# Value projection moved into the attention stage, two shared PSUM banks for projections and transposes, four-deep layernorm staging and a reordered prologue

A Trainium2 kernel in raw Bass, reviewed for correctness before it was run.

## The reference

~~~python
import numpy as np
import jax
import jax.numpy as jnp
def _softmax(x, axis=-1):
    return jax.nn.softmax(x, axis=axis)
def _gelu(x):
    return jax.nn.gelu(x, approximate=True)
def _silu(x):
    return jax.nn.silu(x)
def _sigmoid(x):
    return jax.nn.sigmoid(x)
def _layernorm(x, axis=-1, eps=1e-05):
    m = jnp.mean(x, axis=axis, keepdims=True)
    v = jnp.var(x, axis=axis, keepdims=True)
    return (x - m) / jnp.sqrt(v + eps)
def _scatter_add(tgt, idx, src, axis=0):
    return tgt.at[idx].add(src)
def _segment_sum(src, seg, n):
    return jax.ops.segment_sum(src, seg, n)
kernel_name = 'mk_adj_preln_d1_adj_r2_2ffb13'
def setup_inputs(seed: int=0):
    np.random.seed(seed)
    _w = jnp.asarray
    def _rec_inputs():
        import jax
        import jax.numpy as jnp
        _gk = jax.random.key(seed)
        x = -0.0001538 + 1 * jax.random.normal(jax.random.fold_in(_gk, 1), (64, 128, 384), jnp.float32)
        _a = jax.random.bernoulli(jax.random.fold_in(_gk, 2), 0.125, (64, 128, 128))
        _af = _a.astype(jnp.float32)
        _af = _af * jax.random.uniform(jax.random.fold_in(_gk, 3), (64, 128, 128), jnp.float32, 0.05, 0.999992)
        adj = _af
        return (x, adj)
    x, adj = _rec_inputs()
    def _L0_gnn_setup():
        import jax, jax.numpy as jnp
        import numpy as np
        B, N, D, H = (8, 512, 384, 12)
        HD = D // H
        def _split_heads(x):
            b, n, _ = x.shape
            return x.reshape(b, n, H, HD).transpose(0, 2, 1, 3)
        key = jax.random.key(seed)
        ks = jax.random.split(key, 10)
        input_graph = jax.random.normal(ks[0], (B, N, D), dtype=jnp.float32)
        u = jax.random.uniform(ks[1], (B, N, N), dtype=jnp.float32)
        keep = jax.random.uniform(ks[2], (B, N, N)) < 0.15
        adj = jnp.where(keep, u, 0.0)
        s = 1.0 / np.sqrt(D)
        Wq = jax.random.normal(ks[3], (D, D), dtype=jnp.float32) * s
        bq = jnp.zeros((D,), dtype=jnp.float32)
        Wk = jax.random.normal(ks[4], (D, D), dtype=jnp.float32) * s
        bk = jnp.zeros((D,), dtype=jnp.float32)
        Wv = jax.random.normal(ks[5], (D, D), dtype=jnp.float32) * s
        bv = jnp.zeros((D,), dtype=jnp.float32)
        beta = jnp.asarray(0.1, dtype=jnp.float32)
        return {'input_graph': input_graph, 'adj': adj, 'Wq': Wq, 'bq': bq, 'Wk': Wk, 'bk': bk, 'Wv': Wv, 'bv': bv, 'beta': beta}
    _L0_gnn_all = _L0_gnn_setup()
    _L0_gnn_in = {k: v for k, v in _L0_gnn_all.items() if k in ('Wq', 'bq', 'Wk', 'bk', 'Wv', 'bv', 'beta')}
    del _L0_gnn_all
    return {'x': x, 'adj': adj, 'L0_gnn_Wq': _L0_gnn_in['Wq'], 'L0_gnn_bq': _L0_gnn_in['bq'], 'L0_gnn_Wk': _L0_gnn_in['Wk'], 'L0_gnn_bk': _L0_gnn_in['bk'], 'L0_gnn_Wv': _L0_gnn_in['Wv'], 'L0_gnn_bv': _L0_gnn_in['bv'], 'L0_gnn_beta': _L0_gnn_in['beta']}
def reference(x, adj, L0_gnn_Wq, L0_gnn_bq, L0_gnn_Wk, L0_gnn_bk, L0_gnn_Wv, L0_gnn_bv, L0_gnn_beta):
    import jax
    import jax.numpy as jnp
    def _L0_gnn_ref(input_graph, adj, Wq, bq, Wk, bk, Wv, bv, beta):
        import jax, jax.numpy as jnp
        import numpy as np
        B, N, D, H = (8, 512, 384, 12)
        HD = D // H
        def _split_heads(x):
            b, n, _ = x.shape
            return x.reshape(b, n, H, HD).transpose(0, 2, 1, 3)
        q = _split_heads(input_graph @ Wq + bq)
        k = _split_heads(input_graph @ Wk + bk)
        v = _split_heads(input_graph @ Wv + bv)
        scores = jnp.einsum('bhqd,bhkd->bhqk', q, k) / jnp.sqrt(jnp.asarray(HD, input_graph.dtype))
        adj_e = adj[:, None, :, :]
        scores = scores + beta * adj_e
        scores = jnp.where(adj_e > 0, scores, jnp.asarray(-9000000000000000.0, scores.dtype))
        probs = jax.nn.softmax(scores, axis=-1)
        out = jnp.einsum('bhqk,bhkd->bhqd', probs, v)
        return out.transpose(0, 2, 1, 3).reshape(input_graph.shape[0], input_graph.shape[1], D)
    h = jnp.maximum(_layernorm(x, axis=-1), 0.0)
    x = x + _L0_gnn_ref(h, adj, L0_gnn_Wq, L0_gnn_bq, L0_gnn_Wk, L0_gnn_bk, L0_gnn_Wv, L0_gnn_bv, L0_gnn_beta)
    return x
_drawn_inputs = setup_inputs
def setup_inputs(seed=0):
    import zlib
    import numpy as np
    out = dict(_drawn_inputs(seed))
    spreads = {'L0_gnn_bq': (0.0, 0.8), 'L0_gnn_bk': (0.0, 0.8), 'L0_gnn_bv': (0.0, 0.1)}
    factors = {}
    for name, (base, spread) in spreads.items():
        noise = np.random.default_rng([zlib.crc32(name.encode()), seed]).standard_normal(out[name].shape)
        drawn = base * np.exp(spread * noise) if base else spread * noise
        out[name] = jnp.asarray(drawn.astype(out[name].dtype))
    for name, factor in factors.items():
        out[name] = (out[name] * factor).astype(out[name].dtype)
    return out
~~~

## The kernel before

This version passed the check below.

~~~python
from contextlib import ExitStack
import concourse.bass as bass
from concourse import mybir
F32 = mybir.dt.float32
F32R = mybir.dt.float32r
ALU = mybir.AluOpType
ACT = mybir.ActivationFunctionType
AX = mybir.AxisListType
HEADS = 12
GROUP = 4
EPS = 1e-5
MASKED = -9.0e15
RING = 4
QK_UNITS = 6
UNIT_A = [0, 2, 4, 5]
UNIT_B = [1, 3]
def gnn_attention(nc, x, adj, wq, bq, wk, bk, wv, bv, beta, out):
    B, N, D = x.shape
    HD = D // HEADS
    P = 128
    KC = D // P
    HC = P // HD
    NG = B // GROUP
    SCALE = float(HD) ** -0.5
    assert N == P and D % P == 0 and P % HD == 0 and KC == 3 and HC == 4 and NG == 16
    FIRST_LOOP, LAST_LOOP = 2, NG - 3
    x_v = x.rearrange("(g s) t d -> t g s d", s=GROUP)
    adj_v = adj.rearrange("(g s) q k -> q g s k", s=GROUP)
    with ExitStack() as ctx:
        def sb(name, shape, dt=F32):
            return ctx.enter_context(nc.sbuf_tensor(name, shape, dt))
        def pb(name, shape):
            return ctx.enter_context(nc.psum_tensor(name, shape, F32))
        def sem(name):
            return ctx.enter_context(nc.semaphore(name))
        w_raw = sb("w_raw", [P, KC, 3 * D])
        w_hi = sb("w_hi", [P, KC, 3 * D], F32R)
        w_lo = sb("w_lo", [P, KC, 3 * D], F32R)
        ident = sb("ident", [P, P])
        bq_raw = sb("bq_raw", [P, KC])
        bq_scaled = sb("bq_scaled", [P, KC])
        bk_col = sb("bk_col", [P, KC])
        bv_rows = sb("bv_rows", [P, D])
        beta_col = sb("beta_col", [P, 1])
        minus_half = sb("minus_half", [P, 1])
        eps_col = sb("eps_col", [P, 1])
        x_ring = sb("x_ring", [P, RING * GROUP * D])
        bn6 = sb("bn6", [P, 2, 6])
        meanvar = sb("meanvar", [P, 2, 2])
        var_eps = sb("var_eps", [P, 2])
        rstd = sb("rstd", [P, 2])
        xhat = sb("xhat", [P, 2, D])
        h_hi = [sb(f"h_hi{i}", [P, KC, GROUP * N], F32R) for i in range(2)]
        h_lo = [sb(f"h_lo{i}", [P, KC, GROUP * N], F32R) for i in range(2)]
        qk = [sb(f"qk{i}", [P, QK_UNITS, GROUP * N]) for i in range(2)]
        v = [sb(f"v{i}", [P, GROUP, D]) for i in range(2)]
        adj_in = [sb(f"adj_in{i}", [P, GROUP, N]) for i in range(2)]
        mask_term = sb("mask_term", [P, GROUP, N])
        bias = [sb(f"bias{i}", [P, GROUP, N]) for i in range(2)]
        probs = sb("probs", [P, 2, HC, KC, N])
        negmax = sb("negmax", [P, 2, HEADS])
        rowsum = sb("rowsum", [P, 2, HEADS])
        rinv = sb("rinv", [P, HEADS])
        probsT = sb("probsT", [P, KC, HC * N])
        outT = sb("outT", [P, D])
        y = sb("y", [P, 2, D])
        S_ps = pb("S_ps", [P, HC, 512])
        PT_ps = pb("PT_ps", [P, 2, 512])
        QK_ps = pb("QK_ps", [P, 512])
        G_ps = pb("G_ps", [P, 512])
        outT_ps = S_ps[:, 0, 0:D]
        out_ps = PT_ps[:, 1, 0:D]
        w_loaded, const_loaded = sem("w_loaded"), sem("const_loaded")
        ident_zeroed, ident_ready = sem("ident_zeroed"), sem("ident_ready")
        consts_set = sem("consts_set")
        w_hi_ready, w_lo_ready = sem("w_hi_ready"), sem("w_lo_ready")
        bq_ready = sem("bq_ready")
        x_loaded = [sem(f"x_loaded{i}") for i in range(2)]
        adj_loaded = [sem(f"adj_loaded{i}") for i in range(2)]
        bn6_ready, stats_ready, eps_added, rstd_ready = sem("bn6_ready"), sem("stats_ready"), sem("eps_added"), sem("rstd_ready")
        xhat_ready, hT_in_psum = sem("xhat_ready"), sem("hT_in_psum")
        h_hi_stored, h_lo_stored = sem("h_hi_stored"), sem("h_lo_stored")
        v_in_psum, v_stored = sem("v_in_psum"), sem("v_stored")
        qk_in_psum, qk_stored = sem("qk_in_psum"), sem("qk_stored")
        mask_ready, bias_ready = sem("mask_ready"), sem("bias_ready")
        scores_in_psum, masked, negmax_ready = sem("scores_in_psum"), sem("masked"), sem("negmax_ready")
        probs_ready = [sem(f"probs_ready{m}") for m in range(KC)]
        pT_in_psum = [sem(f"pT_in_psum{m}") for m in range(KC)]
        pT_stored = [sem(f"pT_stored{m}") for m in range(KC)]
        pv_done = [sem(f"pv_done{m}") for m in range(KC)]
        outT_stored, out_in_psum = sem("outT_stored"), sem("out_in_psum")
        rinv_ready, normalised, y_ready = sem("rinv_ready"), sem("normalised"), sem("y_ready")
        out_written = [sem(f"out_written{i}") for i in range(2)]
        class Slot:
            def __init__(self, i, off, s):
                self.i, self.off, self.s = i, off, s
                self.static = isinstance(i, int)
                n = 2 * i + off if self.static else FIRST_LOOP
                self.T = -1 <= n <= NG - 2
                self.P = 0 <= n <= NG - 1
                self.A = 1 <= n <= NG
                self.O = 0 <= 4 * (n - 1) + s - 1 < B
                self.par = off % 2
                self.t = self.count(1)
                self.p = self.count(0)
                self.a = self.count(-1)
                self.o = self.a - 1
                if self.static and not self.T:
                    self.t = B
                if self.static and not self.P:
                    self.p = B if n >= NG else 0
                if self.static and n > NG:
                    self.a = B
            def count(self, d):
                return 8 * self.i + (4 * (self.off + d) + self.s)
            def groups(self, d):
                return 2 * self.i + (self.off + d)
            def pairs(self, d):
                return self.i + ((self.off + d) // 2 + 1)
            def units(self, u):
                return 12 * self.i + (QK_UNITS * self.off + u)
            def ring(self, d, s=0):
                half, low = (self.off + d) // 2, (self.off + d) % 2
                return ((self.i + half) % (RING // 2)) * (2 * GROUP * D) + (low * GROUP + s) * D
        def started(count):
            return not isinstance(count, int) or count > 0
        def slots(eng, body):
            for n in range(-1, FIRST_LOOP):
                for s in range(GROUP):
                    body(Slot(n // 2, n % 2, s))
            with eng.Fori(FIRST_LOOP // 2, (LAST_LOOP + 1) // 2) as i:
                for off in range(2):
                    for s in range(GROUP):
                        body(Slot(i, off, s))
            for n in range(LAST_LOOP + 1, NG + 1):
                for s in range(GROUP):
                    body(Slot(n // 2, n % 2, s))
            body(Slot((NG + 1) // 2, (NG + 1) % 2, 0))
        block = ctx.enter_context(nc.Block())
        @block.sync
        def _(sp):
            sp.dma_start(x_ring[:, 0:GROUP * D].rearrange("p (s d) -> p s d", s=GROUP), x_v[:, 0, :, :]).then_inc(x_loaded[0], 16)
            for c, w in enumerate((wq, wk, wv)):
                sp.dma_start(w_raw[:, :, c * D:(c + 1) * D], w.rearrange("(k p) n -> p k n", p=P)).then_inc(w_loaded, 16)
            with nc.allow_non_contiguous_dma(reason="bias columns, once"):
                sp.dma_start(bq_raw[:, :], bq.rearrange("(m p) -> p m", p=P)).then_inc(const_loaded, 16)
                sp.dma_start(bk_col[:, :], bk.rearrange("(m p) -> p m", p=P)).then_inc(const_loaded, 16)
            sp.dma_start(bv_rows[:, :], bv.rearrange("(a n) -> a n", a=1).broadcast_to([P, D])).then_inc(const_loaded, 16)
            sp.dma_start(beta_col[:, :], beta.rearrange("(a n) -> a n", a=1).broadcast_to([P, 1])).then_inc(const_loaded, 16)
            def slot(z):
                if z.O:
                    sp.wait_ge(y_ready, z.o + 1)
                    sp.dma_start(out[bass.ds(z.o, 1), :, :].rearrange("b t d -> t (b d)"),
                                 y[:, (z.s - 1) % 2, :]).then_inc(out_written[(z.s - 1) % 2], 16)
                if z.T and z.s == 0:
                    if started(z.groups(0)):
                        sp.wait_ge(bias_ready, z.groups(0))
                    sp.dma_start(adj_in[(z.par + 1) % 2][:, :, :],
                                 adj_v[:, bass.ds(z.groups(1), 1), :, :].rearrange("q g s k -> q (g s) k")).then_inc(adj_loaded[(z.par + 1) % 2], 16)
                    if not (z.static and z.groups(2) >= NG):
                        if started(z.count(-1)):
                            sp.wait_ge(y_ready, z.count(-1))
                        sp.dma_start(x_ring[:, bass.ds(z.ring(2), GROUP * D)].rearrange("p (s d) -> p s d", s=GROUP),
                                     x_v[:, bass.ds(z.groups(2), 1), :, :].rearrange("t g s d -> t (g s) d")).then_inc(x_loaded[z.par], 16)
            slots(sp, slot)
            for q in out_written:
                sp.wait_ge(q, 16 * B // 2)
        @block.gpsimd
        def _(pool):
            nc.gpsimd.memset(minus_half[:, :], -0.5).then_inc(consts_set, 1)
            nc.gpsimd.memset(eps_col[:, :], EPS).then_inc(consts_set, 1)
            nc.gpsimd.memset(ident[:, :], 0.0).then_inc(ident_zeroed, 1)
            pool.wait_ge(ident_zeroed, 1)
            nc.gpsimd.affine_select(out=ident[:, :], in_=ident[:, :], compare_op=ALU.not_equal, fill=1.0, base=0,
                                    pattern=[[-1, P]], channel_multiplier=1).then_inc(ident_ready, 1)
            pool.wait_ge(consts_set, 2)
            def slot(z):
                e = z.s % 2
                if z.T:
                    pool.wait_ge(stats_ready, z.t + 1)
                    nc.gpsimd.tensor_tensor(var_eps[:, e:e + 1], meanvar[:, e, 1:2], eps_col[:, :], ALU.add).then_inc(eps_added, 1)
                    pool.wait_ge(eps_added, z.t + 1)
                    if started(z.t - 1):
                        pool.wait_ge(xhat_ready, z.t - 1)
                    nc.gpsimd.tensor_tensor(rstd[:, e:e + 1], var_eps[:, e:e + 1], minus_half[:, :], ALU.pow).then_inc(rstd_ready, 1)
                if z.O:
                    e = (z.s - 1) % 2
                    xs = x_ring[:, bass.ds(z.ring(-1, z.s - 1) if z.s else z.ring(-2, GROUP - 1), D)]
                    pool.wait_ge(normalised, z.o + 1)
                    nc.gpsimd.tensor_tensor(y[:, e, :], y[:, e, :], xs, ALU.add).then_inc(y_ready, 1)
            slots(pool, slot)
        @block.scalar
        def _(act):
            act.wait_ge(w_loaded, 48)
            for c in range(3):
                nc.scalar.copy(w_hi[:, :, c * D:(c + 1) * D], w_raw[:, :, c * D:(c + 1) * D]).then_inc(w_hi_ready, 1)
            act.wait_ge(const_loaded, 64)
            nc.scalar.mul(bq_scaled[:, :], bq_raw[:, :], SCALE).then_inc(bq_ready, 1)
            act.wait_ge(bq_ready, 1)
            def store_probsT(z, m):
                act.wait_ge(pT_in_psum[m], z.o + 1)
                if started(z.o):
                    act.wait_ge(pv_done[m], z.o)
                nc.scalar.copy(probsT[:, m, :], PT_ps[:, m % 2, :]).then_inc(pT_stored[m], 1)
            def store_qk(z, u):
                act.wait_ge(qk_in_psum, z.units(u + 1))
                if started(z.count(-1) - z.s):
                    act.wait_ge(scores_in_psum, z.count(-1) - z.s)
                if u < KC:
                    nc.scalar.activation(qk[z.par][:, u, :], QK_ps[:, :], ACT.Identity, bias=bq_scaled[:, u:u + 1],
                                         scale=SCALE).then_inc(qk_stored, 1)
                else:
                    nc.scalar.activation(qk[z.par][:, u, :], QK_ps[:, :], ACT.Identity,
                                         bias=bk_col[:, u - KC:u - KC + 1]).then_inc(qk_stored, 1)
            def exponentials(z, m):
                e = z.s % 2
                if m == 0:
                    act.wait_ge(negmax_ready, z.a + 1)
                    if started(z.a - 1):
                        act.wait_ge(rinv_ready, z.a - 1)
                for j in range(HC):
                    s = probs[:, e, j, m, :]
                    last = nc.scalar.activation(s, s, ACT.Exp, bias=negmax[:, e, j * KC + m:j * KC + m + 1],
                                                accum_out=rowsum[:, e, m * HC + j:m * HC + j + 1])
                last.then_inc(probs_ready[m], 1)
            def slot(z):
                if z.O:
                    for m in range(KC):
                        store_probsT(z, m)
                if z.A:
                    exponentials(z, 0)
                if z.P:
                    store_qk(z, UNIT_A[z.s])
                if z.T:
                    act.wait_ge(hT_in_psum, z.t + 1)
                    nc.scalar.activation(h_hi[(z.par + 1) % 2][:, :, z.s * N:(z.s + 1) * N],
                                         G_ps[:, 0:D].rearrange("p (k t) -> p k t", k=KC), ACT.Relu).then_inc(h_hi_stored, 1)
                if z.A:
                    exponentials(z, 1)
                if z.A:
                    exponentials(z, 2)
                if z.P and z.s < 2:
                    store_qk(z, UNIT_B[z.s])
            slots(act, slot)
        @block.vector
        def _(dve):
            for c in range(3):
                dve.wait_ge(w_hi_ready, c + 1)
                ws = slice(c * D, (c + 1) * D)
                nc.vector.tensor_tensor(w_lo[:, :, ws], w_raw[:, :, ws], w_hi[:, :, ws].bitcast(F32), ALU.subtract).then_inc(w_lo_ready, 1)
            dve.wait_ge(const_loaded, 64)
            def slot(z):
                e, eo = z.s % 2, (z.s - 1) % 2
                if z.T:
                    xs = x_ring[:, bass.ds(z.ring(1, z.s), D)]
                    if z.s == 0:
                        dve.wait_ge(x_loaded[(z.par + 1) % 2], 16 * z.pairs(1))
                    nc.vector.bn_stats(bn6[:, e, :], xs).then_inc(bn6_ready, 1)
                    dve.wait_ge(bn6_ready, 1).then_inc(bn6_ready, -1)
                    nc.vector.bn_aggr(meanvar[:, e, :], bn6[:, e, :]).then_inc(stats_ready, 1)
                if z.A:
                    dve.wait_ge(scores_in_psum, z.a + 1)
                    if z.s == 0:
                        dve.wait_ge(bias_ready, z.groups(0))
                    if started(z.a - 1):
                        dve.wait_ge(pT_in_psum[2], z.a - 1)
                    nc.vector.tensor_tensor(probs[:, e, :, :, :], S_ps[:, :, 0:KC * N].rearrange("p j (m k) -> p j m k", m=KC),
                                            bias[(z.par + 1) % 2][:, z.s, :].unsqueeze(1).unsqueeze(1).broadcast_to([P, HC, KC, N]),
                                            ALU.add).then_inc(masked, 1)
                    dve.wait_ge(masked, z.a + 1)
                    nc.vector.tensor_reduce(negmax[:, e, :], probs[:, e, :, :, :].rearrange("p j m k -> p (j m) k"), axis=AX.X,
                                            op=ALU.max, negate=True).then_inc(negmax_ready, 1)
                if z.P:
                    dve.wait_ge(v_in_psum, z.p + 1)
                    if started(z.count(-2) + 1):
                        dve.wait_ge(pv_done[2], z.count(-2) + 1)
                    nc.vector.tensor_tensor(v[z.par][:, z.s, :], G_ps[:, 0:D], bv_rows[:, :], ALU.add).then_inc(v_stored, 1)
                if z.T:
                    dve.wait_ge(rstd_ready, z.t + 1)
                    if started(z.t - 1):
                        dve.wait_ge(hT_in_psum, z.t - 1)
                    nc.vector.tensor_scalar(xhat[:, e, :], xs, meanvar[:, e, 0:1], rstd[:, e:e + 1], ALU.subtract, ALU.mult).then_inc(xhat_ready, 1)
                if z.O:
                    dve.wait_ge(pv_done[2], z.o + 1)
                    if started(z.o):
                        dve.wait_ge(out_in_psum, z.o)
                    nc.vector.tensor_copy(outT[:, :], outT_ps).then_inc(outT_stored, 1)
                    dve.wait_ge(probs_ready[2], z.o + 1)
                    if started(z.o):
                        dve.wait_ge(normalised, z.o)
                    nc.vector.reciprocal(rinv[:, :], rowsum[:, eo, :]).then_inc(rinv_ready, 1)
                    dve.wait_ge(rinv_ready, z.o + 1)
                    dve.wait_ge(out_in_psum, z.o + 1)
                    if z.s == 0:
                        done = 4 * z.i + (2 * (z.off - 1) - 1)
                    else:
                        done = 4 * z.i + (2 * (z.off - 1) + (z.s - 1) // 2)
                    if started(done):
                        dve.wait_ge(out_written[eo], 16 * done)
                    nc.vector.tensor_tensor(y[:, eo, :].rearrange("p (h d) -> p h d", d=HD), out_ps.rearrange("p (h d) -> p h d", d=HD),
                                            rinv[:, :].unsqueeze(2).broadcast_to([P, HEADS, HD]), ALU.mult).then_inc(normalised, 1)
                if z.T:
                    hs = slice(z.s * N, (z.s + 1) * N)
                    dve.wait_ge(h_hi_stored, z.t + 1)
                    nc.vector.scalar_tensor_tensor(out=h_lo[(z.par + 1) % 2][:, :, hs], in0=G_ps[:, 0:D].rearrange("p (k t) -> p k t", k=KC),
                                                   scalar=0.0, in1=h_hi[(z.par + 1) % 2][:, :, hs].bitcast(F32),
                                                   op0=ALU.max, op1=ALU.subtract).then_inc(h_lo_stored, 1)
                if z.P and z.s == GROUP - 1:
                    dve.wait_ge(adj_loaded[z.par], 16 * z.pairs(0))
                    if started(z.groups(0)):
                        dve.wait_ge(bias_ready, z.groups(0))
                    nc.vector.tensor_scalar(mask_term[:, :, :], adj_in[z.par][:, :, :], 0.0, MASKED, ALU.is_le, ALU.mult).then_inc(mask_ready, 1)
                    dve.wait_ge(mask_ready, z.groups(1))
                    if started(z.count(-1) - z.s):
                        dve.wait_ge(masked, z.count(-1) - z.s)
                    nc.vector.scalar_tensor_tensor(out=bias[z.par][:, :, :], in0=adj_in[z.par][:, :, :], scalar=beta_col[:, 0:1],
                                                   in1=mask_term[:, :, :], op0=ALU.mult, op1=ALU.add).then_inc(bias_ready, 1)
            slots(dve, slot)
        @block.tensor
        def _(pe):
            pe.wait_ge(ident_ready, 1)
            def terms(z, k, cols, rows):
                hi, lo = h_hi[z.par], h_lo[z.par]
                return ((w_hi[:, k, cols], hi[:, k, rows]), (w_lo[:, k, cols], hi[:, k, rows]), (w_hi[:, k, cols], lo[:, k, rows]))
            def qk_matmuls(z, u, part):
                pairs = [t for k in range(KC) for t in terms(z, k, slice(u * P, (u + 1) * P), slice(0, GROUP * N))]
                if part[0] == 0:
                    if z.s == 0 and u == 0:
                        pe.wait_ge(h_lo_stored, z.count(1) if z.T else B)
                    if started(z.units(u)):
                        pe.wait_ge(qk_stored, z.units(u))
                for n in part:
                    last = nc.tensor.matmul(QK_ps[:, :], pairs[n][0], pairs[n][1], start=(n == 0), stop=(n == len(pairs) - 1))
                if part[-1] == len(pairs) - 1:
                    last.then_inc(qk_in_psum, 1)
            def transpose_probs(z, m):
                pe.wait_ge(probs_ready[m], z.o + 1)
                if m == 2:
                    pe.wait_ge(pT_stored[0], z.o + 1)
                elif m == 1 and started(z.o):
                    pe.wait_ge(normalised, z.o)
                elif started(z.o):
                    pe.wait_ge(pT_stored[2], z.o)
                for j in range(HC):
                    last = nc.tensor.transpose(PT_ps[:, m % 2, j * N:(j + 1) * N], probs[:, (z.s - 1) % 2, j, m, :], ident[:, :])
                last.then_inc(pT_in_psum[m], 1)
            def probs_times_v(z, m):
                pe.wait_ge(pT_stored[m], z.o + 1)
                vo = v[(z.par + 1) % 2 if z.s else z.par]
                so = (z.s - 1) % GROUP
                for j in range(HC):
                    h = m * HC + j
                    last = nc.tensor.matmul(outT_ps[j * HD:(j + 1) * HD, m * N:(m + 1) * N], vo[:, so, h * HD:(h + 1) * HD],
                                            probsT[:, m, j * N:(j + 1) * N], start=True, stop=True, tile_position=(0, j * HD))
                last.then_inc(pv_done[m], 1)
            def slot(z):
                if z.A:
                    if z.s == 0:
                        pe.wait_ge(qk_stored, z.units(0))
                    if started(z.a):
                        pe.wait_ge(masked, z.a)
                    if started(z.a - 1):
                        pe.wait_ge(outT_stored, z.a - 1)
                    ts = slice(z.s * N, (z.s + 1) * N)
                    qk_a = qk[(z.par + 1) % 2]
                    for m in range(KC):
                        for j in range(HC):
                            rs = slice(j * HD, (j + 1) * HD)
                            last = nc.tensor.matmul(S_ps[:, j, m * N:(m + 1) * N], qk_a[rs, m, ts], qk_a[rs, KC + m, ts],
                                                    start=True, stop=True, tile_position=(j * HD, 0))
                    last.then_inc(scores_in_psum, 1)
                if z.O:
                    transpose_probs(z, 0)
                if z.P:
                    if not z.static or z.T or z.s == 0:
                        pe.wait_ge(h_lo_stored, z.t)
                    if z.static and z.s == 0 and z.p == 0:
                        pe.wait_ge(w_lo_ready, 3)
                    if started(z.p):
                        pe.wait_ge(v_stored, z.p)
                    pairs = [(hh, ww) for k in range(KC) for ww, hh in terms(z, k, slice(2 * D, 3 * D), slice(z.s * N, (z.s + 1) * N))]
                    for n, (hh, ww) in enumerate(pairs):
                        last = nc.tensor.matmul(G_ps[:, 0:D], hh, ww, start=(n == 0), stop=(n == len(pairs) - 1))
                    last.then_inc(v_in_psum, 1)
                if z.O:
                    transpose_probs(z, 1)
                    if z.A:
                        pe.wait_ge(masked, z.a + 1)
                    pe.wait_ge(v_stored, z.o + 1)
                    probs_times_v(z, 0)
                    transpose_probs(z, 2)
                    probs_times_v(z, 1)
                if z.P:
                    qk_matmuls(z, UNIT_A[z.s], range(0, 4))
                if z.O:
                    probs_times_v(z, 2)
                if z.P:
                    qk_matmuls(z, UNIT_A[z.s], range(4, 9))
                if z.O:
                    pe.wait_ge(outT_stored, z.o + 1)
                    pe.wait_ge(pT_stored[1], z.o + 1)
                    for m in range(KC):
                        last = nc.tensor.transpose(out_ps[:, m * N:(m + 1) * N], outT[:, m * N:(m + 1) * N], ident[:, :])
                    last.then_inc(out_in_psum, 1)
                if z.T:
                    pe.wait_ge(xhat_ready, z.t + 1)
                    if z.P:
                        pe.wait_ge(v_stored, z.p + 1)
                    if started(z.t):
                        pe.wait_ge(h_lo_stored, z.t)
                    for k in range(KC):
                        last = nc.tensor.transpose(G_ps[:, k * N:(k + 1) * N], xhat[:, z.s % 2, k * P:(k + 1) * P], ident[:, :])
                    last.then_inc(hT_in_psum, 1)
                if z.P and z.s < 2:
                    qk_matmuls(z, UNIT_B[z.s], range(0, 9))
            slots(pe, slot)
_INS = ['x', 'adj', 'L0_gnn_Wq', 'L0_gnn_bq', 'L0_gnn_Wk', 'L0_gnn_bk', 'L0_gnn_Wv', 'L0_gnn_bv', 'L0_gnn_beta']
def kernel(**inputs):
    import numpy as _np
    import concourse.bacc as _bacc
    from concourse import mybir as _mybir
    from concourse.bass_utils import run_bass_kernel_spmd as _run
    nc = _bacc.Bacc("TRN2", target_bir_lowering=False, num_devices=1)
    arrays, args = {}, []
    for name in _INS:
        a = _np.ascontiguousarray(inputs[name])
        if a.ndim == 0:
            a = a.reshape(1)
        arrays[f"in_{name}_dram"] = a
        args.append(nc.dram_tensor(f"in_{name}_dram", a.shape, _mybir.dt.from_np(a.dtype), kind="ExternalInput").ap())
    out = nc.dram_tensor("out_0_dram", inputs["x"].shape, _mybir.dt.from_np(_np.dtype("float32")), kind="ExternalOutput").ap()
    gnn_attention(nc, *args, out)
    r = _run(nc, [arrays], core_ids=[0])
    return r.results[0]["out_0_dram"]
~~~

## The change

The change computes the value projection one group later, beside the attention of the sample that uses it, so `v` shrinks from two whole groups to two samples. The two projection banks become `G_ps[:, 0]` and `G_ps[:, 1]`, shared between Q/K units, V and the transposed activations so that consecutive products alternate banks. Layernorm staging grows to four samples, which lets the first group be normalised ahead of its transposes. Weights are awaited one matrix at a time, so the first products can start before all of `w_lo` exists.

~~~diff
--- before.py
+++ after.py
@@ -44,34 +44,33 @@
         beta_col = sb("beta_col", [P, 1])
         minus_half = sb("minus_half", [P, 1])
         eps_col = sb("eps_col", [P, 1])
         x_ring = sb("x_ring", [P, RING * GROUP * D])
-        bn6 = sb("bn6", [P, 2, 6])
-        meanvar = sb("meanvar", [P, 2, 2])
-        var_eps = sb("var_eps", [P, 2])
-        rstd = sb("rstd", [P, 2])
-        xhat = sb("xhat", [P, 2, D])
+        bn6 = sb("bn6", [P, GROUP, 6])
+        meanvar = sb("meanvar", [P, GROUP, 2])
+        var_eps = sb("var_eps", [P, GROUP])
+        rstd = sb("rstd", [P, GROUP])
+        xhat = sb("xhat", [P, GROUP, D])
         h_hi = [sb(f"h_hi{i}", [P, KC, GROUP * N], F32R) for i in range(2)]
         h_lo = [sb(f"h_lo{i}", [P, KC, GROUP * N], F32R) for i in range(2)]
         qk = [sb(f"qk{i}", [P, QK_UNITS, GROUP * N]) for i in range(2)]
-        v = [sb(f"v{i}", [P, GROUP, D]) for i in range(2)]
         adj_in = [sb(f"adj_in{i}", [P, GROUP, N]) for i in range(2)]
         mask_term = sb("mask_term", [P, GROUP, N])
         bias = [sb(f"bias{i}", [P, GROUP, N]) for i in range(2)]
         probs = sb("probs", [P, 2, HC, KC, N])
+        v = sb("v", [P, 2, D])
         negmax = sb("negmax", [P, 2, HEADS])
         rowsum = sb("rowsum", [P, 2, HEADS])
         rinv = sb("rinv", [P, HEADS])
         probsT = sb("probsT", [P, KC, HC * N])
         outT = sb("outT", [P, D])
         y = sb("y", [P, 2, D])
         S_ps = pb("S_ps", [P, HC, 512])
         PT_ps = pb("PT_ps", [P, 2, 512])
-        QK_ps = pb("QK_ps", [P, 512])
-        G_ps = pb("G_ps", [P, 512])
+        G_ps = pb("G_ps", [P, 2, 512])
         outT_ps = S_ps[:, 0, 0:D]
         out_ps = PT_ps[:, 1, 0:D]
-        w_loaded, const_loaded = sem("w_loaded"), sem("const_loaded")
+        w_loaded, const_loaded = [sem(f"w_loaded{c}") for c in range(3)], sem("const_loaded")
         ident_zeroed, ident_ready = sem("ident_zeroed"), sem("ident_ready")
         consts_set = sem("consts_set")
         w_hi_ready, w_lo_ready = sem("w_hi_ready"), sem("w_lo_ready")
         bq_ready = sem("bq_ready")
@@ -79,11 +78,11 @@
         adj_loaded = [sem(f"adj_loaded{i}") for i in range(2)]
         bn6_ready, stats_ready, eps_added, rstd_ready = sem("bn6_ready"), sem("stats_ready"), sem("eps_added"), sem("rstd_ready")
         xhat_ready, hT_in_psum = sem("xhat_ready"), sem("hT_in_psum")
         h_hi_stored, h_lo_stored = sem("h_hi_stored"), sem("h_lo_stored")
-        v_in_psum, v_stored = sem("v_in_psum"), sem("v_stored")
         qk_in_psum, qk_stored = sem("qk_in_psum"), sem("qk_stored")
         mask_ready, bias_ready = sem("mask_ready"), sem("bias_ready")
+        v_in_psum, v_stored = sem("v_in_psum"), sem("v_stored")
         scores_in_psum, masked, negmax_ready = sem("scores_in_psum"), sem("masked"), sem("negmax_ready")
         probs_ready = [sem(f"probs_ready{m}") for m in range(KC)]
         pT_in_psum = [sem(f"pT_in_psum{m}") for m in range(KC)]
         pT_stored = [sem(f"pT_stored{m}") for m in range(KC)]
@@ -101,15 +100,12 @@
                 self.A = 1 <= n <= NG
                 self.O = 0 <= 4 * (n - 1) + s - 1 < B
                 self.par = off % 2
                 self.t = self.count(1)
-                self.p = self.count(0)
                 self.a = self.count(-1)
                 self.o = self.a - 1
                 if self.static and not self.T:
                     self.t = B
-                if self.static and not self.P:
-                    self.p = B if n >= NG else 0
                 if self.static and n > NG:
                     self.a = B
             def count(self, d):
                 return 8 * self.i + (4 * (self.off + d) + self.s)
@@ -121,8 +117,10 @@
                 return 12 * self.i + (QK_UNITS * self.off + u)
             def ring(self, d, s=0):
                 half, low = (self.off + d) // 2, (self.off + d) % 2
                 return ((self.i + half) % (RING // 2)) * (2 * GROUP * D) + (low * GROUP + s) * D
+        def hT_bank(z):
+            return G_ps[:, 0 if z.s < 2 else 1, 0:D]
         def started(count):
             return not isinstance(count, int) or count > 0
         def slots(eng, body):
             for n in range(-1, FIRST_LOOP):
@@ -140,9 +138,9 @@
         @block.sync
         def _(sp):
             sp.dma_start(x_ring[:, 0:GROUP * D].rearrange("p (s d) -> p s d", s=GROUP), x_v[:, 0, :, :]).then_inc(x_loaded[0], 16)
             for c, w in enumerate((wq, wk, wv)):
-                sp.dma_start(w_raw[:, :, c * D:(c + 1) * D], w.rearrange("(k p) n -> p k n", p=P)).then_inc(w_loaded, 16)
+                sp.dma_start(w_raw[:, :, c * D:(c + 1) * D], w.rearrange("(k p) n -> p k n", p=P)).then_inc(w_loaded[c], 16)
             with nc.allow_non_contiguous_dma(reason="bias columns, once"):
                 sp.dma_start(bq_raw[:, :], bq.rearrange("(m p) -> p m", p=P)).then_inc(const_loaded, 16)
                 sp.dma_start(bk_col[:, :], bk.rearrange("(m p) -> p m", p=P)).then_inc(const_loaded, 16)
             sp.dma_start(bv_rows[:, :], bv.rearrange("(a n) -> a n", a=1).broadcast_to([P, D])).then_inc(const_loaded, 16)
@@ -174,15 +172,15 @@
             nc.gpsimd.affine_select(out=ident[:, :], in_=ident[:, :], compare_op=ALU.not_equal, fill=1.0, base=0,
                                     pattern=[[-1, P]], channel_multiplier=1).then_inc(ident_ready, 1)
             pool.wait_ge(consts_set, 2)
             def slot(z):
-                e = z.s % 2
+                e = z.s
                 if z.T:
                     pool.wait_ge(stats_ready, z.t + 1)
                     nc.gpsimd.tensor_tensor(var_eps[:, e:e + 1], meanvar[:, e, 1:2], eps_col[:, :], ALU.add).then_inc(eps_added, 1)
                     pool.wait_ge(eps_added, z.t + 1)
-                    if started(z.t - 1):
-                        pool.wait_ge(xhat_ready, z.t - 1)
+                    if started(z.t - 3):
+                        pool.wait_ge(xhat_ready, z.t - 3)
                     nc.gpsimd.tensor_tensor(rstd[:, e:e + 1], var_eps[:, e:e + 1], minus_half[:, :], ALU.pow).then_inc(rstd_ready, 1)
                 if z.O:
                     e = (z.s - 1) % 2
                     xs = x_ring[:, bass.ds(z.ring(-1, z.s - 1) if z.s else z.ring(-2, GROUP - 1), D)]
@@ -190,10 +188,10 @@
                     nc.gpsimd.tensor_tensor(y[:, e, :], y[:, e, :], xs, ALU.add).then_inc(y_ready, 1)
             slots(pool, slot)
         @block.scalar
         def _(act):
-            act.wait_ge(w_loaded, 48)
             for c in range(3):
+                act.wait_ge(w_loaded[c], 16)
                 nc.scalar.copy(w_hi[:, :, c * D:(c + 1) * D], w_raw[:, :, c * D:(c + 1) * D]).then_inc(w_hi_ready, 1)
             act.wait_ge(const_loaded, 64)
             nc.scalar.mul(bq_scaled[:, :], bq_raw[:, :], SCALE).then_inc(bq_ready, 1)
             act.wait_ge(bq_ready, 1)
@@ -202,16 +200,17 @@
                 if started(z.o):
                     act.wait_ge(pv_done[m], z.o)
                 nc.scalar.copy(probsT[:, m, :], PT_ps[:, m % 2, :]).then_inc(pT_stored[m], 1)
             def store_qk(z, u):
+                bank = G_ps[:, 0 if u in UNIT_A else 1, :]
                 act.wait_ge(qk_in_psum, z.units(u + 1))
                 if started(z.count(-1) - z.s):
                     act.wait_ge(scores_in_psum, z.count(-1) - z.s)
                 if u < KC:
-                    nc.scalar.activation(qk[z.par][:, u, :], QK_ps[:, :], ACT.Identity, bias=bq_scaled[:, u:u + 1],
+                    nc.scalar.activation(qk[z.par][:, u, :], bank, ACT.Identity, bias=bq_scaled[:, u:u + 1],
                                          scale=SCALE).then_inc(qk_stored, 1)
                 else:
-                    nc.scalar.activation(qk[z.par][:, u, :], QK_ps[:, :], ACT.Identity,
+                    nc.scalar.activation(qk[z.par][:, u, :], bank, ACT.Identity,
                                          bias=bk_col[:, u - KC:u - KC + 1]).then_inc(qk_stored, 1)
             def exponentials(z, m):
                 e = z.s % 2
                 if m == 0:
@@ -222,43 +221,73 @@
                     s = probs[:, e, j, m, :]
                     last = nc.scalar.activation(s, s, ACT.Exp, bias=negmax[:, e, j * KC + m:j * KC + m + 1],
                                                 accum_out=rowsum[:, e, m * HC + j:m * HC + j + 1])
                 last.then_inc(probs_ready[m], 1)
+            def high_part(z):
+                act.wait_ge(hT_in_psum, z.t + 1)
+                nc.scalar.activation(h_hi[(z.par + 1) % 2][:, :, z.s * N:(z.s + 1) * N],
+                                     hT_bank(z).rearrange("p (k t) -> p k t", k=KC), ACT.Relu).then_inc(h_hi_stored, 1)
             def slot(z):
                 if z.O:
                     for m in range(KC):
                         store_probsT(z, m)
                 if z.A:
                     exponentials(z, 0)
                 if z.P:
                     store_qk(z, UNIT_A[z.s])
-                if z.T:
-                    act.wait_ge(hT_in_psum, z.t + 1)
-                    nc.scalar.activation(h_hi[(z.par + 1) % 2][:, :, z.s * N:(z.s + 1) * N],
-                                         G_ps[:, 0:D].rearrange("p (k t) -> p k t", k=KC), ACT.Relu).then_inc(h_hi_stored, 1)
+                if z.T and z.s >= 2:
+                    high_part(z)
                 if z.A:
                     exponentials(z, 1)
-                if z.A:
                     exponentials(z, 2)
                 if z.P and z.s < 2:
                     store_qk(z, UNIT_B[z.s])
+                if z.T and z.s < 2:
+                    high_part(z)
             slots(act, slot)
         @block.vector
         def _(dve):
-            for c in range(3):
+            def weights_low(c):
                 dve.wait_ge(w_hi_ready, c + 1)
                 ws = slice(c * D, (c + 1) * D)
                 nc.vector.tensor_tensor(w_lo[:, :, ws], w_raw[:, :, ws], w_hi[:, :, ws].bitcast(F32), ALU.subtract).then_inc(w_lo_ready, 1)
-            dve.wait_ge(const_loaded, 64)
+            def statistics(z):
+                if z.s == 0:
+                    dve.wait_ge(x_loaded[(z.par + 1) % 2], 16 * z.pairs(1))
+                nc.vector.bn_stats(bn6[:, z.s, :], x_ring[:, bass.ds(z.ring(1, z.s), D)]).then_inc(bn6_ready, 1)
+                dve.wait_ge(bn6_ready, 1).then_inc(bn6_ready, -1)
+                nc.vector.bn_aggr(meanvar[:, z.s, :], bn6[:, z.s, :]).then_inc(stats_ready, 1)
+            def normalise(z):
+                dve.wait_ge(rstd_ready, z.t + 1)
+                if started(z.t - 3):
+                    dve.wait_ge(hT_in_psum, z.t - 3)
+                nc.vector.tensor_scalar(xhat[:, z.s, :], x_ring[:, bass.ds(z.ring(1, z.s), D)], meanvar[:, z.s, 0:1],
+                                        rstd[:, z.s:z.s + 1], ALU.subtract, ALU.mult).then_inc(xhat_ready, 1)
+            def low_part(z):
+                hs = slice(z.s * N, (z.s + 1) * N)
+                dve.wait_ge(h_hi_stored, z.t + 1)
+                nc.vector.scalar_tensor_tensor(out=h_lo[(z.par + 1) % 2][:, :, hs], in0=hT_bank(z).rearrange("p (k t) -> p k t", k=KC),
+                                               scalar=0.0, in1=h_hi[(z.par + 1) % 2][:, :, hs].bitcast(F32),
+                                               op0=ALU.max, op1=ALU.subtract).then_inc(h_lo_stored, 1)
             def slot(z):
                 e, eo = z.s % 2, (z.s - 1) % 2
+                first = z.static and z.T and not z.P
+                if first and z.s == 0:
+                    ahead = [Slot(z.i, z.off, s) for s in range(GROUP)]
+                    for w in ahead:
+                        statistics(w)
+                    for w in ahead:
+                        normalise(w)
+                    weights_low(0)
+                if first:
+                    low_part(z)
+                    if z.s == GROUP - 1:
+                        weights_low(1)
+                        weights_low(2)
+                        dve.wait_ge(const_loaded, 64)
+                    return
                 if z.T:
-                    xs = x_ring[:, bass.ds(z.ring(1, z.s), D)]
-                    if z.s == 0:
-                        dve.wait_ge(x_loaded[(z.par + 1) % 2], 16 * z.pairs(1))
-                    nc.vector.bn_stats(bn6[:, e, :], xs).then_inc(bn6_ready, 1)
-                    dve.wait_ge(bn6_ready, 1).then_inc(bn6_ready, -1)
-                    nc.vector.bn_aggr(meanvar[:, e, :], bn6[:, e, :]).then_inc(stats_ready, 1)
+                    statistics(z)
                 if z.A:
                     dve.wait_ge(scores_in_psum, z.a + 1)
                     if z.s == 0:
                         dve.wait_ge(bias_ready, z.groups(0))
@@ -269,18 +298,14 @@
                                             ALU.add).then_inc(masked, 1)
                     dve.wait_ge(masked, z.a + 1)
                     nc.vector.tensor_reduce(negmax[:, e, :], probs[:, e, :, :, :].rearrange("p j m k -> p (j m) k"), axis=AX.X,
                                             op=ALU.max, negate=True).then_inc(negmax_ready, 1)
-                if z.P:
-                    dve.wait_ge(v_in_psum, z.p + 1)
-                    if started(z.count(-2) + 1):
-                        dve.wait_ge(pv_done[2], z.count(-2) + 1)
-                    nc.vector.tensor_tensor(v[z.par][:, z.s, :], G_ps[:, 0:D], bv_rows[:, :], ALU.add).then_inc(v_stored, 1)
+                    dve.wait_ge(v_in_psum, z.a + 1)
+                    if started(z.a - 1):
+                        dve.wait_ge(pv_done[2], z.a - 1)
+                    nc.vector.tensor_tensor(v[:, e, :], G_ps[:, 1, 0:D], bv_rows[:, :], ALU.add).then_inc(v_stored, 1)
                 if z.T:
-                    dve.wait_ge(rstd_ready, z.t + 1)
-                    if started(z.t - 1):
-                        dve.wait_ge(hT_in_psum, z.t - 1)
-                    nc.vector.tensor_scalar(xhat[:, e, :], xs, meanvar[:, e, 0:1], rstd[:, e:e + 1], ALU.subtract, ALU.mult).then_inc(xhat_ready, 1)
+                    normalise(z)
                 if z.O:
                     dve.wait_ge(pv_done[2], z.o + 1)
                     if started(z.o):
                         dve.wait_ge(out_in_psum, z.o)
@@ -299,13 +324,9 @@
                         dve.wait_ge(out_written[eo], 16 * done)
                     nc.vector.tensor_tensor(y[:, eo, :].rearrange("p (h d) -> p h d", d=HD), out_ps.rearrange("p (h d) -> p h d", d=HD),
                                             rinv[:, :].unsqueeze(2).broadcast_to([P, HEADS, HD]), ALU.mult).then_inc(normalised, 1)
                 if z.T:
-                    hs = slice(z.s * N, (z.s + 1) * N)
-                    dve.wait_ge(h_hi_stored, z.t + 1)
-                    nc.vector.scalar_tensor_tensor(out=h_lo[(z.par + 1) % 2][:, :, hs], in0=G_ps[:, 0:D].rearrange("p (k t) -> p k t", k=KC),
-                                                   scalar=0.0, in1=h_hi[(z.par + 1) % 2][:, :, hs].bitcast(F32),
-                                                   op0=ALU.max, op1=ALU.subtract).then_inc(h_lo_stored, 1)
+                    low_part(z)
                 if z.P and z.s == GROUP - 1:
                     dve.wait_ge(adj_loaded[z.par], 16 * z.pairs(0))
                     if started(z.groups(0)):
                         dve.wait_ge(bias_ready, z.groups(0))
@@ -318,20 +339,27 @@
             slots(dve, slot)
         @block.tensor
         def _(pe):
             pe.wait_ge(ident_ready, 1)
-            def terms(z, k, cols, rows):
-                hi, lo = h_hi[z.par], h_lo[z.par]
+            def terms(par, k, cols, rows):
+                hi, lo = h_hi[par], h_lo[par]
                 return ((w_hi[:, k, cols], hi[:, k, rows]), (w_lo[:, k, cols], hi[:, k, rows]), (w_hi[:, k, cols], lo[:, k, rows]))
             def qk_matmuls(z, u, part):
-                pairs = [t for k in range(KC) for t in terms(z, k, slice(u * P, (u + 1) * P), slice(0, GROUP * N))]
+                pairs = [t for k in range(KC) for t in terms(z.par, k, slice(u * P, (u + 1) * P), slice(0, GROUP * N))]
+                bank = 0 if u in UNIT_A else 1
                 if part[0] == 0:
-                    if z.s == 0 and u == 0:
-                        pe.wait_ge(h_lo_stored, z.count(1) if z.T else B)
-                    if started(z.units(u)):
-                        pe.wait_ge(qk_stored, z.units(u))
+                    if z.static and z.units(u) in (0, KC):
+                        pe.wait_ge(w_lo_ready, 1 + u // KC)
+                    if bank == 1:
+                        if z.A:
+                            pe.wait_ge(v_stored, z.a + 1)
+                    else:
+                        if z.T or z.s == 0:
+                            pe.wait_ge(h_lo_stored, z.t)
+                        if started(z.units(u)):
+                            pe.wait_ge(qk_stored, z.units(u))
                 for n in part:
-                    last = nc.tensor.matmul(QK_ps[:, :], pairs[n][0], pairs[n][1], start=(n == 0), stop=(n == len(pairs) - 1))
+                    last = nc.tensor.matmul(G_ps[:, bank, :], pairs[n][0], pairs[n][1], start=(n == 0), stop=(n == len(pairs) - 1))
                 if part[-1] == len(pairs) - 1:
                     last.then_inc(qk_in_psum, 1)
             def transpose_probs(z, m):
                 pe.wait_ge(probs_ready[m], z.o + 1)
@@ -345,13 +373,11 @@
                     last = nc.tensor.transpose(PT_ps[:, m % 2, j * N:(j + 1) * N], probs[:, (z.s - 1) % 2, j, m, :], ident[:, :])
                 last.then_inc(pT_in_psum[m], 1)
             def probs_times_v(z, m):
                 pe.wait_ge(pT_stored[m], z.o + 1)
-                vo = v[(z.par + 1) % 2 if z.s else z.par]
-                so = (z.s - 1) % GROUP
                 for j in range(HC):
                     h = m * HC + j
-                    last = nc.tensor.matmul(outT_ps[j * HD:(j + 1) * HD, m * N:(m + 1) * N], vo[:, so, h * HD:(h + 1) * HD],
+                    last = nc.tensor.matmul(outT_ps[j * HD:(j + 1) * HD, m * N:(m + 1) * N], v[:, (z.s - 1) % 2, h * HD:(h + 1) * HD],
                                             probsT[:, m, j * N:(j + 1) * N], start=True, stop=True, tile_position=(0, j * HD))
                 last.then_inc(pv_done[m], 1)
             def slot(z):
                 if z.A:
@@ -370,18 +396,21 @@
                                                     start=True, stop=True, tile_position=(j * HD, 0))
                     last.then_inc(scores_in_psum, 1)
                 if z.O:
                     transpose_probs(z, 0)
-                if z.P:
-                    if not z.static or z.T or z.s == 0:
+                if z.A:
+                    if z.T or z.s == 0:
                         pe.wait_ge(h_lo_stored, z.t)
-                    if z.static and z.s == 0 and z.p == 0:
+                    if z.s == 0 or z.P:
+                        pe.wait_ge(qk_stored, z.units(UNIT_A[z.s]) if z.P else QK_UNITS * NG)
+                    if z.static and z.a == 0:
                         pe.wait_ge(w_lo_ready, 3)
-                    if started(z.p):
-                        pe.wait_ge(v_stored, z.p)
-                    pairs = [(hh, ww) for k in range(KC) for ww, hh in terms(z, k, slice(2 * D, 3 * D), slice(z.s * N, (z.s + 1) * N))]
+                    if started(z.a):
+                        pe.wait_ge(v_stored, z.a)
+                    pairs = [(hh, ww) for k in range(KC)
+                             for ww, hh in terms((z.par + 1) % 2, k, slice(2 * D, 3 * D), slice(z.s * N, (z.s + 1) * N))]
                     for n, (hh, ww) in enumerate(pairs):
-                        last = nc.tensor.matmul(G_ps[:, 0:D], hh, ww, start=(n == 0), stop=(n == len(pairs) - 1))
+                        last = nc.tensor.matmul(G_ps[:, 1, 0:D], hh, ww, start=(n == 0), stop=(n == len(pairs) - 1))
                     last.then_inc(v_in_psum, 1)
                 if z.O:
                     transpose_probs(z, 1)
                     if z.A:
@@ -401,19 +430,21 @@
                     pe.wait_ge(pT_stored[1], z.o + 1)
                     for m in range(KC):
                         last = nc.tensor.transpose(out_ps[:, m * N:(m + 1) * N], outT[:, m * N:(m + 1) * N], ident[:, :])
                     last.then_inc(out_in_psum, 1)
+                if z.P and z.s < 2:
+                    qk_matmuls(z, UNIT_B[z.s], range(0, 9))
                 if z.T:
                     pe.wait_ge(xhat_ready, z.t + 1)
-                    if z.P:
-                        pe.wait_ge(v_stored, z.p + 1)
                     if started(z.t):
                         pe.wait_ge(h_lo_stored, z.t)
+                    if z.P and z.s < 2:
+                        pe.wait_ge(qk_stored, z.units(UNIT_A[z.s] + 1))
+                    elif z.A and z.s >= 2:
+                        pe.wait_ge(v_stored, z.a + 1)
                     for k in range(KC):
-                        last = nc.tensor.transpose(G_ps[:, k * N:(k + 1) * N], xhat[:, z.s % 2, k * P:(k + 1) * P], ident[:, :])
+                        last = nc.tensor.transpose(hT_bank(z)[:, k * N:(k + 1) * N], xhat[:, z.s, k * P:(k + 1) * P], ident[:, :])
                     last.then_inc(hT_in_psum, 1)
-                if z.P and z.s < 2:
-                    qk_matmuls(z, UNIT_B[z.s], range(0, 9))
             slots(pe, slot)
 _INS = ['x', 'adj', 'L0_gnn_Wq', 'L0_gnn_bq', 'L0_gnn_Wk', 'L0_gnn_bk', 'L0_gnn_Wv', 'L0_gnn_bv', 'L0_gnn_beta']
 def kernel(**inputs):
     import numpy as _np
~~~

## The check

The check is the build for the chip, then a run in the instruction-level simulator with its race detector on. The run must end, and the outputs must be finite and agree with the reference within bounds. The ways it can end:

A. it passes
B. a data race: two accesses to the same memory (SBUF, PSUM or DRAM) that nothing orders, a PSUM bank conflict among them
C. a semaphore race: a wait that different increments can meet, or an increment or clear that is not ordered with a wait and can change what the wait sees
D. deadlock or hang: instructions wait on each other for ever, whether the build finds the cycle, the simulator stops, or the run times out
E. NaN or inf turns up in an output or on the way
F. wrong values: finite, but they differ from the reference by more than the check allows
G. a read of memory that was never written or still holds another tile's data, or an access out of bounds
H. the build refuses the kernel: no space, an operand or instruction that the hardware rules do not allow, or a check of the builder such as low-precision accumulation
I. the chip stops the program with an error

## The review, before the run

Notation: slot (n, s) has `t = 4(n+1)+s`, `a = 4(n-1)+s`, `o = a-1` and `units(u) = 6n+u`.

**Bank 0 (units 0, 2, 4, 5; hT for s<2).**
- A unit A product waits `h_lo_stored >= z.t`, so DVE has drained the last hT. It also waits `qk_stored >= units(u)`, so ACT has drained every earlier unit.
- hT at s<2 waits `z.units(UNIT_A[z.s] + 1)`, which is 6n+1 or 6n+3. That is exactly this slot's unit A stored.
- The split accumulation (`range(0, 4)`, `range(4, 9)`) has only `probs_times_v(z, 2)` between its parts, and that writes S_ps.

**Bank 1 (V; units 1, 3; hT for s>=2).**
- V at s=0 follows hT of (n-1,3), whose drain makes `h_lo_stored` 4n+4 = t.
- V at s=1 and s=2 follows unit 1 or 3; the waits 6n+2 and 6n+4 cover them.
- V at s=3 follows hT of s=2, covered by t.
- Unit B and hT at s>=2 wait `v_stored >= a+1`.
- With no A (n=0), unit 1 follows hT(-1,3), and unit 0's wait for t=4 precedes it on PE. Unit 3 follows unit 1, covered by unit 2's wait for 2. hT(0,2) follows unit 3, covered by unit 4's wait for 4.
- Tail: n=15 has no T, so each V is covered by `v_stored >= a`, by the Q/K waits and at s=0 by `h_lo_stored` 64. At n=16 the wait is `v_stored`, and at s=0 96 units and `h_lo_stored` 64 as well.

**h buffers: the place that deserves the least trust.** V of group n-1 reads `h[(n-1)%2]`, the buffer that T of slot n refills with group n+1.
- It touches only sample s, and V(n,s) precedes the transposes of (n,s) on PE.
- ACT writes `h_hi` after `hT_in_psum >= t+1`, and DVE writes `h_lo` after `h_hi_stored`.
- V's completion is also waited for through `v_stored >= a+1`, by unit B at s<2 and by hT at s>=2. The overwrite is ordered.
- All six Q/K units of a group finish inside their own slot n.

**v ring of two.** Sample a writes `v[:, s%2]` after `pv_done[2] >= a-1`, so sample a-2 has been read. PE reads `(z.s - 1) % 2`, the parity of o, after `v_stored >= o+1`. At n=17 this waits for 64, and V ran for a = 0..63.

**Four-deep staging.** `xhat[s]` is rewritten after `hT_in_psum >= t-3`, and `rstd[s]` after `xhat_ready >= t-3`; both mean sample t-4 was consumed. `meanvar[s]` is rewritten after DVE's own normalise of t-4, which waited for Pool's result.

**Prologue.** Four statistics precede four normalises with distinct slots, and no t-3 wait is active for t=0..3. Pool needs only `stats_ready`. ACT copies all weights before its first `high_part`, so `weights_low(0)` cannot block a cycle. `bn6_ready` rises and falls within DVE's own program order.

**Weights and constants.** Unit 0 waits `w_lo_ready` 1, unit 3 waits 2 and the first V waits 3, matching 384-column chunks. Each `w_loaded[c]` has one DMA. `const_loaded` 64 precedes the first use of `beta_col` and `bv_rows`.

**Deadlock.** DVE's `v_in_psum` wait needs only previous-slot stores and earlier PE work. The mask addition that PE needs later comes before it on DVE. For s<2, ACT stores unit A, then unit B, then `high_part`; PE issues unit A, unit B, then hT. For s>=2, ACT takes hT before `exponentials(z, 1)`, and hT needs nothing from those exponentials. No cycle appears.

**Capacity, build and numerics.** S_ps, PT_ps and G_ps use 4+2+2 = 8 banks, the whole of PSUM as the Trainium skill's "PSUM — Partial Sum Buffer" page counts it. SBUF use falls. No use of the deleted `z.p`, `QK_ps` or `xs` in DVE remains. The arithmetic and the hi/lo terms are unchanged.

Chances: A 90%, B 3%, C 2%, D 2%, E 0.5%, F 1%, G 0.5%, H 1%, I 0%.

Forecast: A

## The result

The version failed with a semaphore race.

~~~text
SemaphoreRace: SP (I-63) increments semaphore 110:x_loaded0 from 16 to 32 and is not ordered after DVE (I-1269)'s wait for it >= 16, which can be met by SP (I-52) (incremented it to 16) and also by this update: on hardware the wait may pass after either.
~~~

## The repair

A later version passed the same check. Against the failing version:

~~~diff
--- before.py
+++ after.py
@@ -156,6 +156,8 @@
                     sp.dma_start(adj_in[(z.par + 1) % 2][:, :, :],
                                  adj_v[:, bass.ds(z.groups(1), 1), :, :].rearrange("q g s k -> q (g s) k")).then_inc(adj_loaded[(z.par + 1) % 2], 16)
                     if not (z.static and z.groups(2) >= NG):
+                        if started(z.t):
+                            sp.wait_ge(stats_ready, z.t)
                         if started(z.count(-1)):
                             sp.wait_ge(y_ready, z.count(-1))
                         sp.dma_start(x_ring[:, bass.ds(z.ring(2), GROUP * D)].rearrange("p (s d) -> p s d", s=GROUP),
~~~

## Why

**The fault.** `x_loaded[0]` counts two loads that can be in flight together. DVE's wait for the first load does not exclude an increment from the second.

**First load (I-52).** This is the `x_ring[:, 0:GROUP * D]` load of group 0, which takes the semaphore to 16.

**The wait.** `dve.wait_ge(x_loaded[(z.par + 1) % 2], 16 * z.pairs(1))` at n = -1 has i = -1, off = 1 and par = 1. That selects semaphore 0, and `pairs(1)` is -1 + 1 + 1 = 1, so the wait is for 16. At n = 1 the same line gives 2, so n = -1 is the only wait for 16 on this semaphore.

**Second load (I-63).** SP's DMAs count out as follows:
- I-52 is x group 0, I-53 to 55 the weights and I-56 to 59 the constants.
- I-60 and I-61 are adj group 0 and x group 1, at n = -1.
- I-62 and I-63 are adj group 1 and x group 2, at n = 0.

At n = 0 the load goes to `x_loaded[z.par]` with par 0, taking it from 16 to 32. Both guards before it are off there. `started(z.groups(0))` tests 0 and `started(z.count(-1))` tests -4. `z.O` is also false, so SP runs from I-52 to I-63 without a single wait. Either load can therefore contribute to DVE's 16, as the message says.

**Why only here.** From n = 1 on, SP waits `bias_ready >= n`. DVE raises that at s = 3 of slot n-1, after its `x_loaded` wait for group n at s = 0. The load of group n+2 on the same parity is then ordered.

**What the change did.** SP's x loads and their guards are the same in the version that passed. What moved is DVE's wait. It used to follow three `w_hi_ready` waits, behind ACT's `w_loaded` 48, and `const_loaded` 64. All of those come from DMAs that SP issued after I-52. Now `statistics(w)` runs before `weights_low(0)` and the constants, so `x_loaded[0]` is the only thing telling DVE that group 0 has arrived.

The likely reason the old version passed is that the race detector took those waits as placing I-52 before the `x_loaded` wait, so it had nothing left to decide. Another reading is that the old wait simply ran after both increments in the simulator. No output shown decides between them.

**The repair.** It adds `sp.wait_ge(stats_ready, z.t)` before the x load. At s = 0, `z.t` is 4(n+1). For n = -1 it is 0 and no wait is emitted. For n = 0 SP waits for 4.

The fourth `stats_ready` increment comes from the last `bn_aggr` of the `ahead` loop, after DVE has passed its x wait on the same engine. I-63 is not even issued before that, so only I-52 can meet the wait. This is a real order between the engines and not a silencing of the check.

For n >= 1 the new wait adds nothing: `bias_ready >= n` is raised after `statistics` of slot (n-1, 3), which brings `stats_ready` to 4(n+1). The `y_ready` lines below it in the diff are unchanged context. A wait at n = 0 alone should be enough (not run).

## On a chip

It could do harm on a chip: the Trainium skill's "DMA: Bandwidth & Descriptors" page says that when two DMAs in flight share a semaphore, the later one's early engine completions can fill the count, and it records stale partitions read on trn2. Here DVE would take statistics of group 0 rows that have not landed. Some DMA engines would have to finish their share of I-63, the eleventh transfer after I-52, while another is still finishing I-52, so the window looks small; this kernel was not run on a chip.

## The review in hindsight

The gap is in the prologue check, whose sentences are true as far as they go: "Four statistics precede four normalises with distinct slots, and no t-3 wait is active for t=0..3. Pool needs only `stats_ready`." It checked the staging buffers and the consumers, and took the arrival of x as given. `x_loaded` does not appear anywhere in the review, although the change moves its first wait to the very front of DVE's program.

The review counted DMAs per semaphore for the weights ("Each `w_loaded[c]` has one DMA") but did not ask the same of `x_loaded[0]`, which gets one DMA per even group. Following SP from its first load to n = 0 would have shown the second increment behind two guards that test 0 and -4. The old DVE prologue, with its waits on weights and constants, would have shown what had stood in front of the wait until then. Case C was given 2%.

The ordering checks on the G_ps banks, the h buffers and the v ring are not contradicted by the run, and the repair leaves those parts alone.

## What to carry to other kernels

When a wait is moved earlier in an engine's program, list the waits it used to stand behind and ask which of them carried the order. For a semaphore shared by several DMAs, check what keeps the next DMA's increment from filling the consumer's wait for the previous one: issuing it only after the consumer has passed that wait does. Do this with real numbers on the first trips, where guards such as `started(...)` drop the waits that hold in the steady state.
